# Rescheduling of the Wd split and the Wgu magnitude passes across the attention pairs of the fused cross-attention and MoE kernel

A Trainium2 kernel in raw Bass, reviewed for correctness before it was run.

## The reference

~~~python
import numpy as np
import jax
import jax.numpy as jnp
def _softmax(x, axis=-1):
    return jax.nn.softmax(x, axis=axis)
def _gelu(x):
    return jax.nn.gelu(x, approximate=True)
def _silu(x):
    return jax.nn.silu(x)
def _sigmoid(x):
    return jax.nn.sigmoid(x)
def _layernorm(x, axis=-1, eps=1e-05):
    m = jnp.mean(x, axis=axis, keepdims=True)
    v = jnp.var(x, axis=axis, keepdims=True)
    return (x - m) / jnp.sqrt(v + eps)
def _scatter_add(tgt, idx, src, axis=0):
    return tgt.at[idx].add(src)
def _segment_sum(src, seg, n):
    return jax.ops.segment_sum(src, seg, n)
kernel_name = 'mk_xattn_ffn_d1_seqx_r8_7d4d0a'
def setup_inputs(seed: int=0):
    np.random.seed(seed)
    _w = jnp.asarray
    def _rec_inputs():
        import jax
        import jax.numpy as jnp
        _rk = jax.random.key(seed)
        x = -0.0002928 + 1 * jax.random.normal(jax.random.fold_in(_rk, 1), (32, 128, 128), jnp.float32)
        _lenS = 128 - jax.random.randint(jax.random.fold_in(_rk, 7), (32,), 0, max(1, 128 // 4) + 1, jnp.int32)
        _lenS2 = 128 - jax.random.randint(jax.random.fold_in(_rk, 8), (32,), 0, max(1, 128 // 4) + 1, jnp.int32)
        _ctx_1024P = jax.random.normal(jax.random.fold_in(_rk, 11), (32, 16, 128), jnp.float32)
        _ctx_1024c = jax.random.dirichlet(jax.random.fold_in(_rk, 511), 0.3 * jnp.ones((16,), jnp.float32), (32, 128))
        _ctx_1024t = jnp.einsum('bsk,bkd->bsd', _ctx_1024c, _ctx_1024P)
        _ctx_1024t = _ctx_1024t * jax.lax.rsqrt(jnp.mean(jnp.square(_ctx_1024t)) + 1e-12) * 0.953939
        ctx_1024 = -1.39393e-06 + 0.999914 * (_ctx_1024t + 0.3 * jax.random.normal(jax.random.fold_in(_rk, 611), (32, 128, 128), jnp.float32))
        return (x, ctx_1024)
    x, ctx_1024 = _rec_inputs()
    def _L0_xattn_setup():
        import jax, jax.numpy as jnp
        import numpy as np
        HEADS = 16
        DIM_HEAD = 64
        key = jax.random.key(seed)
        k1, k2, k3, k4 = jax.random.split(key, 4)
        b, sq, skv, dim = (2, 256, 256, 128)
        inner = HEADS * DIM_HEAD
        return {'x_q': jax.random.normal(k1, (b, sq, dim), dtype=jnp.float32), 'x_kv': jax.random.normal(k2, (b, skv, dim), dtype=jnp.float32), 'W_qkv': jax.random.normal(k3, (dim, 3 * inner), dtype=jnp.float32) * dim ** (-0.5), 'W_out': jax.random.normal(k4, (inner, dim), dtype=jnp.float32) * inner ** (-0.5), 'b_out': jnp.zeros((dim,), dtype=jnp.float32)}
    _L0_xattn_all = _L0_xattn_setup()
    _L0_xattn_in = {k: v for k, v in _L0_xattn_all.items() if k in ('W_qkv', 'W_out', 'b_out')}
    del _L0_xattn_all
    def _L0_ffn_setup():
        import jax, jax.numpy as jnp
        import numpy as np
        B, S, H = (1, 128, 128)
        E = 128
        NEXP = 16
        TOPK = 2
        ALPHA = 1.702
        LIMIT = 7.0
        def _moe_forward(x, Wg, bg, Wgu, bgu, Wd, bd):
            b, s, h = x.shape
            xt = x.reshape(-1, h)
            logits = xt @ Wg.T + bg
            top_vals, top_idx = jax.lax.top_k(logits, TOPK)
            rw = jax.nn.softmax(top_vals.astype(jnp.float32), axis=-1).astype(xt.dtype)
            onehot = jax.nn.one_hot(top_idx, NEXP, dtype=xt.dtype)
            cw = jnp.einsum('tk,tke->te', rw, onehot)
            gu = jnp.einsum('th,ehf->tef', xt, Wgu) + bgu[None]
            gate = gu[..., ::2]
            up = gu[..., 1::2]
            gate = jnp.minimum(gate, LIMIT)
            up = jnp.clip(up, -LIMIT, LIMIT)
            glu = gate * jax.nn.sigmoid(gate * ALPHA)
            gated = (up + 1.0) * glu
            out_e = jnp.einsum('tef,efh->teh', gated, Wd) + bd[None]
            out = jnp.einsum('teh,te->th', out_e, cw)
            return out.reshape(b, s, h)
        key = jax.random.key(seed)
        ks = jax.random.split(key, 8)
        hidden_states = jax.random.normal(ks[0], (B, S, H), dtype=jnp.float32)
        Wg = jax.random.normal(ks[1], (NEXP, H), dtype=jnp.float32) / np.sqrt(H)
        bg = jax.random.normal(ks[2], (NEXP,), dtype=jnp.float32) * 0.01
        Wgu = jax.random.normal(ks[3], (NEXP, H, 2 * E), dtype=jnp.float32) / np.sqrt(H)
        bgu = jax.random.normal(ks[4], (NEXP, 2 * E), dtype=jnp.float32) * 0.01
        Wd = jax.random.normal(ks[5], (NEXP, E, H), dtype=jnp.float32) / np.sqrt(E)
        bd = jax.random.normal(ks[6], (NEXP, H), dtype=jnp.float32) * 0.01
        return {'hidden_states': hidden_states, 'Wg': Wg, 'bg': bg, 'Wgu': Wgu, 'bgu': bgu, 'Wd': Wd, 'bd': bd}
    _L0_ffn_all = _L0_ffn_setup()
    _L0_ffn_in = {k: v for k, v in _L0_ffn_all.items() if k in ('Wg', 'bg', 'Wgu', 'bgu', 'Wd', 'bd')}
    del _L0_ffn_all
    return {'x': x, 'ctx_1024': ctx_1024, 'L0_xattn_W_qkv': _L0_xattn_in['W_qkv'], 'L0_xattn_W_out': _L0_xattn_in['W_out'], 'L0_xattn_b_out': _L0_xattn_in['b_out'], 'L0_ffn_Wg': _L0_ffn_in['Wg'], 'L0_ffn_bg': _L0_ffn_in['bg'], 'L0_ffn_Wgu': _L0_ffn_in['Wgu'], 'L0_ffn_bgu': _L0_ffn_in['bgu'], 'L0_ffn_Wd': _L0_ffn_in['Wd'], 'L0_ffn_bd': _L0_ffn_in['bd']}
def reference(x, ctx_1024, L0_xattn_W_qkv, L0_xattn_W_out, L0_xattn_b_out, L0_ffn_Wg, L0_ffn_bg, L0_ffn_Wgu, L0_ffn_bgu, L0_ffn_Wd, L0_ffn_bd):
    import jax
    import jax.numpy as jnp
    def _L0_xattn_ref(x_q, x_kv, W_qkv, W_out, b_out):
        import jax, jax.numpy as jnp
        import numpy as np
        HEADS = 16
        DIM_HEAD = 64
        b, sq, dim = x_q.shape
        skv = x_kv.shape[1]
        inner = HEADS * DIM_HEAD
        scale = DIM_HEAD ** (-0.5)
        qkv = jnp.concatenate([x_q, x_kv], axis=1) @ W_qkv
        q, k, v = jnp.split(qkv, 3, axis=-1)
        q = q[:, :sq].reshape(b, sq, HEADS, DIM_HEAD).transpose(0, 2, 1, 3)
        k = k[:, sq:].reshape(b, skv, HEADS, DIM_HEAD).transpose(0, 2, 1, 3)
        v = v[:, sq:].reshape(b, skv, HEADS, DIM_HEAD).transpose(0, 2, 1, 3)
        dots = jnp.einsum('bhqd,bhkd->bhqk', q, k) * scale
        attn = jax.nn.softmax(dots, axis=-1)
        out = jnp.einsum('bhqk,bhkd->bhqd', attn, v)
        out = out.transpose(0, 2, 1, 3).reshape(b, sq, inner)
        return out @ W_out + b_out
    def _L0_ffn_ref(hidden_states, Wg, bg, Wgu, bgu, Wd, bd):
        import jax, jax.numpy as jnp
        import numpy as np
        B, S, H = (1, 128, 128)
        E = 128
        NEXP = 16
        TOPK = 2
        ALPHA = 1.702
        LIMIT = 7.0
        def _moe_forward(x, Wg, bg, Wgu, bgu, Wd, bd):
            b, s, h = x.shape
            xt = x.reshape(-1, h)
            logits = xt @ Wg.T + bg
            top_vals, top_idx = jax.lax.top_k(logits, TOPK)
            rw = jax.nn.softmax(top_vals.astype(jnp.float32), axis=-1).astype(xt.dtype)
            onehot = jax.nn.one_hot(top_idx, NEXP, dtype=xt.dtype)
            cw = jnp.einsum('tk,tke->te', rw, onehot)
            gu = jnp.einsum('th,ehf->tef', xt, Wgu) + bgu[None]
            gate = gu[..., ::2]
            up = gu[..., 1::2]
            gate = jnp.minimum(gate, LIMIT)
            up = jnp.clip(up, -LIMIT, LIMIT)
            glu = gate * jax.nn.sigmoid(gate * ALPHA)
            gated = (up + 1.0) * glu
            out_e = jnp.einsum('tef,efh->teh', gated, Wd) + bd[None]
            out = jnp.einsum('teh,te->th', out_e, cw)
            return out.reshape(b, s, h)
        return _moe_forward(hidden_states, Wg, bg, Wgu, bgu, Wd, bd)
    x = x + _L0_xattn_ref(_layernorm(x, axis=-1), ctx_1024, L0_xattn_W_qkv, L0_xattn_W_out, L0_xattn_b_out)
    x = x + _L0_ffn_ref(_layernorm(x, axis=-1), L0_ffn_Wg, L0_ffn_bg, L0_ffn_Wgu, L0_ffn_bgu, L0_ffn_Wd, L0_ffn_bd)
    return x
_drawn_inputs = setup_inputs
def setup_inputs(seed=0):
    import zlib
    import numpy as np
    out = dict(_drawn_inputs(seed))
    spreads = {'L0_xattn_b_out': (0.0, 0.1)}
    factors = {'L0_ffn_bgu': 8.0, 'L0_ffn_bd': 8.0}
    for name, (base, spread) in spreads.items():
        noise = np.random.default_rng([zlib.crc32(name.encode()), seed]).standard_normal(out[name].shape)
        drawn = base * np.exp(spread * noise) if base else spread * noise
        out[name] = jnp.asarray(drawn.astype(out[name].dtype))
    for name, factor in factors.items():
        out[name] = (out[name] * factor).astype(out[name].dtype)
    return out
~~~

## The kernel before

This version passed the check below.

Parts that the change does not touch are left out, as marked.

~~~python
from contextlib import ExitStack
import concourse.bass as bass
from concourse import mybir
F32 = mybir.dt.float32
F16 = mybir.dt.float16
I32 = mybir.dt.int32
U32 = mybir.dt.uint32
ALU = mybir.AluOpType
ACT = mybir.ActivationFunctionType
AX = mybir.AxisListType
P = 128
HI, LO = 0, 1
TOP = 16.0
TINY = 1e-30
EPS = 1e-5
ALPHA = 1.702
LIMIT = 7.0
NOWHERE = 1 << 20
def xattn_moe_kernel(nc, x, ctx, W_qkv, W_out, b_out, Wg, bg, Wgu, bgu, Wd, bd, out):
    NB, S, D = x.shape
    INNER = W_out.shape[0]
    NE = Wg.shape[0]
    DH = 64
    NH = INNER // DH
    PAIRS = NB // 2
    QUADS = NH // 4
    STEPS = 2 * QUADS
    ALLQ = PAIRS * STEPS
    TOK = NB * S
    ROOM = TOK + P
    ROW = P + 2
    BLOCKS = 2 * TOK // P + NE
    BPAIRS = BLOCKS // 2
    NBUF = 12
    NZ = 6
    VW = DH + 2
    assert S == P and D == P and NE == 16 and STEPS == 8 and BLOCKS == 80
    places = nc.dram_tensor("places", [NE * ROOM + P, ROW], F32, kind="Internal").ap()
    results = nc.dram_tensor("results", [2 * TOK, D], F32, kind="Internal").ap()
    bias_gu_rows = nc.dram_tensor("bias_gu_rows", [2, 2, NE * P], F16, kind="Internal").ap()
    bias_d_rows = nc.dram_tensor("bias_d_rows", [2, NE * P], F16, kind="Internal").ap()
    es = ExitStack()
    with es:
        def sb(name, shape, dt=F32):
            return es.enter_context(nc.sbuf_tensor(name, shape, dt))
        def sem(name):
            return es.enter_context(nc.semaphore(name))
        banks = [es.enter_context(nc.psum_tensor(f"bank{i}", [P, 512], F32)) for i in range(8)]
# ... lines 49 to 55 left out
        ctx_sb = sb("ctx_sb", [P, NB, D])
        stage = sb("stage", [P, 4096])
        w_qkv = sb("w_qkv", [P, 2, 3 * INNER], F16)
        w_out = sb("w_out", [P, 2, 8, D], F16)
# ... lines 60 to 138 left out
        GROUPS = (BLOCKS + 2 + 5) // 6
# ... lines 140 to 164 left out
        def wait(eng, name, value):
            if not isinstance(value, int) or value > 0:
                eng.wait_ge(s[name], value)
        def wait_alone(eng, name, value):
            wait(eng, name, value)
            if not isinstance(value, int):
                eng.sem_inc(s["carrier"], 1)
        def live(p, r, lag):
            return not isinstance(p, int) or 0 <= p * STEPS + r - lag < ALLQ
        def pair_live(q):
            return not isinstance(q, int) or 0 <= q < PAIRS
        USES = {"YT": -2, "LG": -2, "V0": 1, "V1": 1, "RANK": -2, "PREP": 2, "V2": 1, "V3": 1}
        ORDER = list(USES)
        SPREADS = {(0, "LG"): (2, 1), (1, "RANK"): (3, 2), (PAIRS - 2, "PREP"): (5, 2)}
        def misc_before(p, item):
            if not isinstance(p, int):
                return p * len(ORDER) + (misc_before(2, item) - 2 * len(ORDER))
            before = [(pp, it) for pp in range(p) for it in ORDER]
            before += [(p, it) for it in ORDER[:ORDER.index(item)]]
            return 6 + sum(0 <= pp + USES[it] < PAIRS or (pp, it) in SPREADS for pp, it in before)
        FIRST, LAST = 2, PAIRS - 2
        DIRECT = (1, 4, 6)
        VIA = [t for t in range(8) if t not in DIRECT]
        def copied_before(q, t):
            return (q - 1) * len(VIA) + sum(k < t for k in VIA)
        def direct_before(q, t):
            return (q - 1) * len(DIRECT) + sum(k < t for k in DIRECT)
        def qk_item(par, t, half):
            which, blk = (t % 4) // 2, 4 * (t // 4) + 2 * (t % 2)
            return qk[:, par, which, half, blk:blk + 2, :]
        def over_pairs(eng, body):
            for p in range(PAIRS + 2):
                body(p, p % 2)
        STAGES = 5
        def block_live(q, lag):
            return not isinstance(q, int) or 0 <= q - lag < BPAIRS
        def over_blocks(eng, body):
            for q in range(NBUF):
                body(q, q, 0)
            with eng.Fori(1, BPAIRS // NBUF) as i:
                for u in range(NBUF):
                    body(i * NBUF + u, u, i)
            for q in range(BPAIRS // NBUF * NBUF, BPAIRS + STAGES):
                body(q, q % NBUF, q // NBUF)
        def wait_sent(eng, q, u, i, lag):
            if not isinstance(q, int) or q >= lag:
                eng.wait_ge(z_sent[(u - lag) % NZ], i * (NBUF // NZ * 32) + 32 * ((u - lag) // NZ + 1))
        halves = payload[:, :, :, :, 0:P].bitcast(F16)
        rows_in = stage[:, 0:NBUF * 2 * ROW].rearrange("p (b t w) -> p b t w", b=NBUF, t=2)
        rows16 = rows_in[:, :, :, 0:P].bitcast(F16)
        t_bank = [banks[0][:, :].bitcast(F16), banks[1][:, :].bitcast(F16)]
        gu_bank, ht_bank, d_bank, table_bank = banks[2:4], banks[4:6], banks[6:8], banks[7]
        r_in = ctx_sb[:, 0:NB, :].rearrange("p (u c b) d -> p u c b d", u=4, c=2)
        gu_stage = stage[:, :].rearrange("p (e f c) -> p c e f", e=NE, c=2)
        d_stage = stage[:, 0:NE * D].rearrange("p (e n) -> p e n", e=NE)
        def d_chunk(p, r):
            at = (p - 1) * STEPS + r - 6 if isinstance(p, int) else -1
            return at if 0 <= at < 8 else None
        def gu_chunk(p, r):
            return r if p == PAIRS - 1 else None
        block = es.enter_context(nc.Block())
        DEEP = 4
        CHUNK = DEEP * P
        CHUNKS = TOK // CHUNK
        sorted_rows = places[0:NE * ROOM, :].rearrange("(e r) w -> e r w", e=NE)
        @block.sync
        def _(sp):
            for c in range(3):
                third = slice(c * INNER, (c + 1) * INNER)
                sp.dma_start(stage[:, third], W_qkv[:, third]).then_inc(in_w[c], 16)
            sp.dma_start(x_sb[:, 0:4, :], x[0:4].rearrange("b t d -> t b d")).then_inc(in_x[0], 16)
            for c in range(4):
                sp.wait_ge(in_ctx[c], 16)
            by_head = W_out.rearrange("(h j i c d) n -> h c j i d n", h=2, j=2, i=2, c=2)
            for h in range(2):
                for c in range(2):
                    for i in range(2):
                        at = 3 * INNER + (2 * h + c) * 256
                        sp.dma_start(stage[64 * i:64 * i + 64, at:at + 256].rearrange("d (j n) -> d j n", j=2),
                                     by_head[h, c, :, i].rearrange("j d n -> d j n")).then_inc(s["in_wo"], 16)
            sp.dma_start(x_sb[:, 4:NB, :], x[4:NB].rearrange("b t d -> t b d")).then_inc(in_x[1], 16)
            sp.wait_ge(s["w_lo"], 3)
            sp.dma_start(stage[:, 0:NE * D].rearrange("f (e n) -> f e n", e=NE),
                         Wd.rearrange("e f n -> f e n")).then_inc(s["in_wd"], 16)
            sp.wait_ge(s["wo_lo"], 1)
            sp.wait_ge(s["d_lo"], 8)
            sp.dma_start(stage[:, :].rearrange("h (e n) -> h e n", e=NE),
                         Wgu.rearrange("e h n -> h e n")).then_inc(s["in_wgu"], 16)
            sp.wait_ge(s["blank_ok"], 2)
            for c in range(CHUNKS):
                wait(sp, "cleared", 16 * c)
                if c >= 2:
                    sp.wait_ge(scattered[0], 64 * (c - 1))
                sp.dma_start(sorted_rows[:, c * CHUNK:(c + 1) * CHUNK, :].rearrange("e (p k) w -> p e (k w)", k=DEEP),
                             blank[:, :, :].rearrange("p k w -> p (k w)").unsqueeze(1).to_broadcast([P, NE, DEEP * ROW])
                             ).then_inc(s["cleared"], 16)
            wait(sp, "cleared", 16 * CHUNKS)
            sp.dma_start(sorted_rows[:, TOK:ROOM, :].rearrange("e p w -> p e w"),
                         blank[:, 0, :].unsqueeze(1).to_broadcast([P, NE, ROW])).then_inc(s["cleared"], 16)
            sp.wait_ge(s["bias_half"], 3)
            for half in range(2):
                for c in range(2):
                    sp.dma_start(bias_gu_rows[half, c].rearrange("(k f) -> k f", f=16),
                                 bgu_half[:, half, c, :]).then_inc(s["bias_out"], 16)
                sp.dma_start(bias_d_rows[half].rearrange("(k f) -> k f", f=16), bd_half[:, half, :]).then_inc(s["bias_out"], 16)
            sp.wait_ge(s["bias_out"], 16 * 6)
            sp.wait_ge(s["bias_zero"], 2)
            for half in range(2):
                sp.dma_start(bias_gu[half:half + 1].rearrange("o e (c f) -> o e c f", c=2),
                             bias_gu_rows[half:half + 1].rearrange("o c (e f) -> o e c f", e=NE)).then_inc(s["bias_in"], 16)
                sp.dma_start(bias_d[half:half + 1].rearrange("o e f -> o (e f)"), bias_d_rows[half:half + 1]).then_inc(s["bias_in"], 16)
            sp.dma_start(places[NE * ROOM:NE * ROOM + P, :], blank[:, 0, :]).then_inc(s["blank_in"], 16)
            for par in range(2):
# ... lines 278 to 282 left out
            def load(q, u, i):
                if block_live(q, 0):
                    both = sp.value_load(block_starts[0:1, bass.ds(q, 1)], min_val=0, max_val=1024 * 1024 - 1)
                    wait_sent(sp, q, u, i, NBUF)
                    for t, at in enumerate((both % 1024, both // 1024)):
                        place = nc.s_assert_within(at, 0, NE * ROOM // P, skip_runtime_bounds_check_because="the table holds no other") * P
                        sp.dma_start(rows_in[:, u, t, :], places[bass.ds(place, P), :]).then_inc(block_in[u], 16)
            over_blocks(sp, load)
# ... lines 291 to 299 left out
        def _(act):
# ... lines 301 to 319 left out
            for c in range(3):
                third = slice(c * INNER, (c + 1) * INNER)
                nc.scalar.activation(w_qkv[:, HI, third], stage[:, third], ACT.Copy, scale=scale_to[:, 0:1]).then_inc(s["w_hi"], 1)
                if c == 0:
                    act.wait_ge(s["prep_mm"], 1)
                    nc.scalar.activation(xT[:, 0, HI, :], misc_bank[:, :], ACT.Copy).then_inc(s["prep_hi"], 1)
                    scale_ctx(1)
            def copy_qk(q, par, t):
                wait(act, "qk_mm", q * 8 + t + 1)
                if t in DIRECT:
                    wait(act, "score_mm", q * 8 - 8)
                    nc.scalar.activation(qk_item(par, t, HI).rearrange("p i n -> p (i n)"), qk_bank[:, :],
                                         ACT.Copy).then_inc(s["act_high"], 1)
                else:
                    k = copied_before(q, t)
                    wait(act, "qk_split", k - 1)
# ... lines 336 to 354 left out
            def weights_high(p, r):
                if (p, r) == (0, 2):
                    act.wait_ge(s["scales"], 2)
                    nc.scalar.activation(w_out[:, HI].rearrange("p b n -> p (b n)"), stage[:, 3 * INNER:4096], ACT.Copy,
                                         scale=scale_to[:, 2:3]).then_inc(s["wo_hi"], 1)
                k = d_chunk(p, r)
                if k is not None:
                    two = slice(2 * k, 2 * k + 2)
                    act.wait_ge(s["scales2"], 1)
                    act.wait_ge(s["in_wd"], 16)
                    nc.scalar.activation(w_d[:, HI, two], d_stage[:, two], ACT.Copy, scale=scale_to[:, 3:4]).then_inc(s["d_hi"], 1)
                k = gu_chunk(p, r)
                if k is not None:
                    act.wait_ge(s["scales2"], 2)
                    e4, half = slice(4 * (k % 4), 4 * (k % 4) + 4), k // 4
                    nc.scalar.activation(w_gu[:, HI, e4, half * P:(half + 1) * P], gu_stage[:, half, e4], ACT.Copy,
                                         scale=scale_to[:, 5:6]).then_inc(s["gu_hi"], 1)
            def steps(p, par):
                for r in range(STEPS):
                    n = p * STEPS + r
                    if live(p, r, 6):
                        wait(act, "ot_mm", n - 5)
                        wait(act, "out_mm", n - 7)
                        nc.scalar.activation(oT[:, r % 2, HI, :], ot_bank[:, 0:256], ACT.Copy).then_inc(s["ot_hi"], 1)
                    if live(p, r, 1):
# ... lines 380 to 387 left out
                        last.then_inc(s["exp_ok"], 1)
                    if r == (3 if p >= PAIRS else 5) and pair_live(p - 2):
                        wait(act, "best_ok", p * 2 - 2)
                        wait(act, "wgt2_ok", p - 2)
# ... lines 392 to 400 left out
                    if ORDER[r][0] == "V" and pair_live(p + 1):
                        v_high(p + 1, 1 - par, int(ORDER[r][1]))
                    if r == 1 and pair_live(p + 2):
                        scale_ctx(p + 2)
# ... lines 405 to 417 left out
                    if ORDER[r] == "YT" and pair_live(p - 2):
                        wait(act, "yT_mm", p - 1)
                        nc.scalar.activation(yT[:, :], misc_bank[:, 0:256], ACT.Copy).then_inc(s["misc_free"], 1)
                    if isinstance(p, int):
                        weights_high(p, r)
            over_pairs(act, steps)
# ... lines 424 to 449 left out
        def _(pool):
# ... lines 451 to 464 left out
            def inverse_root(ready, count, mean_var, ve, rs, done, adds):
                wait_alone(pool, ready, count)
                nc.gpsimd.tensor_scalar(ve[:, :], mean_var[:, :, 1], EPS, None, ALU.add).then_inc(s["pool_add"], 1)
                wait(pool, "pool_add", adds)
                nc.gpsimd.tensor_tensor(rs[:, :], ve[:, :], minus_half[:, :], ALU.pow).then_inc(s[done], 1)
# ... lines 470 to 510 left out
            def denominators(q):
                wait(pool, "egap_ok", q * 2 + 2)
                nc.gpsimd.tensor_scalar(denom[:, :], egap[:, :], 1.0, None, ALU.add).then_inc(s["denom_ok"], 1)
            def finish_rows(q):
                wait(pool, "wgt_ok", q + 1)
# ... lines 516 to 519 left out
            def scatter(q, rows):
# ... lines 521 to 525 left out
                for j in rows:
                    for c in range(2):
                        nc.gpsimd.indirect_dma_start(
                            out=places, out_offset=bass.IndirectOffsetOnAxis(ap=slots[:, q % 2, 2 * j + c:2 * j + c + 1], axis=0),
                            in_=payload[:, q % 2, j, c, :], in_offset=None).then_inc(scattered[q % 2], 16)
            def adds_before(p):
                if isinstance(p, int):
                    return 2 + sum((pp + 2 < PAIRS) + (0 <= pp - 1 < PAIRS) for pp in range(p))
                return p * 2 + (adds_before(2) - 4)
            def steps(p, par):
                adds = adds_before(p)
                for r in range(STEPS):
                    if pair_live(p + 1) and r in VIA:
                        split_qk(p + 1, 1 - par, r)
# ... lines 540 to 551 left out
                    if r == 7 and pair_live(p - 1):
                        for j in range(2):
                            wait(pool, "yhalf", p * 2 - 1 + j)
                            nc.gpsimd.tensor_tensor(halves[:, 1 - par, j, :, P:2 * P], y[:, j, :].unsqueeze(1).to_broadcast([P, 2, P]),
                                                    halves[:, 1 - par, j, :, 0:P], ALU.subtract).then_inc(s["ylow"], 1)
                    if r == (3 if p >= PAIRS else 6) and pair_live(p - 2):
                        denominators(p - 2)
                    if r == 4 and p >= PAIRS:
# ... lines 560 to 570 left out
            def send(q, u, i):
                if block_live(q, 5):
                    for t in range(2):
                        wait_alone(pool, "z_ok", q * 2 - 9 + t)
                        to = rows_in[:, (u + NBUF - 5) % NBUF, t, P + 1:ROW].bitcast(U32)
                        nc.gpsimd.indirect_dma_start(
                            out=results, out_offset=bass.IndirectOffsetOnAxis(ap=to, axis=0),
                            in_=z[:, (u - 5) % NZ, t, :], in_offset=None,
                            bounds_check=2 * TOK - 1, oob_is_err=False).then_inc(z_sent[(u - 5) % NZ], 16)
            over_blocks(pool, send)
        @block.vector
        def _(dve):
# ... lines 583 to 590 left out
            parts = [0]
            def part_magnitude(ap):
                nc.vector.tensor_reduce(part_largest[:, parts[0]:parts[0] + 1], ap, AX.X, ALU.max,
                                        apply_absolute_value=True).then_inc(s["part_max"], 1)
                parts[0] += 1
            spreads = [0]
            def row_maxima(bank, n):
# ... lines 598 to 600 left out
                dve.wait_ge(s["row_max_ok"], spreads[0])
                nc.vector.tensor_scalar(diag[0:n, 0:n], ident[0:n, 0:n], row_max[0:n, 0:1], None, ALU.mult).then_inc(s["diag_ok"], 1)
                dve.wait_ge(s["spread_mm"], spreads[0])
            def make_scales(a, b, name):
# ... lines 605 to 628 left out
            for c in range(3):
                dve.wait_ge(in_w[c], 16)
                part_magnitude(stage[:, c * INNER:(c + 1) * INNER])
            dve.wait_ge(in_x[0], 16)
            prep_stats(0)
            for c in range(4):
                dve.wait_ge(in_ctx[c], 16)
                part_magnitude(ctx_sb[:, 8 * c:8 * c + 8, :].rearrange("p b d -> p (b d)"))
            dve.wait_ge(s["part_max"], 7)
            magnitude(0, part_largest[:, 0:3])
# ... lines 639 to 645 left out
            def qkv_low(c):
                third = slice(c * INNER, (c + 1) * INNER)
                dve.wait_ge(s["w_hi"], c + 1)
                nc.vector.scalar_tensor_tensor(out=w_qkv[:, LO, third], in0=stage[:, third], scalar=scale_to[:, 0:1],
                                               in1=w_qkv[:, HI, third], op0=ALU.mult, op1=ALU.subtract).then_inc(s["w_lo"], 1)
            def first_low(t):
# ... lines 652 to 665 left out
            for t in range(4, 8):
                first_low(t)
                if t == 4:
                    link(nc.vector.tensor_tensor(fac[:, 4:5], fac[:, 1:2], scale_from[:, 0:1], ALU.mult))
                    link(nc.vector.tensor_scalar(fac[:, 0:1], fac[:, 4:5], DH ** -0.5, None, ALU.mult))
                    nc.vector.tensor_scalar(fac[:, 2:3], fac[:, 4:5], -DH ** -0.5, None, ALU.mult).then_inc(s["factors"], 1)
                v_low(0, 0, t - 4, first_v_bank[t % 2])
                if t == 5:
# ... lines 674 to 677 left out
                nc.vector.tensor_reduce(top[:, first:first + 1], misc_bank[:, P:P + n], AX.X, ALU.max).then_inc(s["misc_free"], 1)
                dve.wait_ge(s["misc_free"], misc_before(p, item) + 1)
            def with_bias(p, item):
                a = SPREADS[p, item][0]
                largest_of(p, item)
                make_scales(a, a + 1, "scales2")
                dve.wait_ge(s["scales2"], 1 if a == 3 else 2)
            def split(hi, lo, src, scale):
                link(nc.vector.tensor_scalar(hi, src, scale, None, ALU.mult))
                nc.vector.scalar_tensor_tensor(out=lo, in0=src, scalar=scale, in1=hi,
                                               op0=ALU.mult, op1=ALU.subtract).then_inc(s["bias_half"], 1)
            dve.wait_ge(s["in_small"], 16 * 5)
            b_up = bgu_sb[:, :].rearrange("p (f c) -> p f c", c=2)[:, :, 1]
            link(nc.vector.tensor_scalar(b_up, b_up, 1.0, None, ALU.add))
            dve.wait_ge(s["wgT_mm"], 1)
            nc.vector.tensor_copy(wg_T[:, :], out_bank[:, 0:NE]).then_inc(s["wgT_ok"], 1)
            def first_weights(q):
                wait(dve, "denom_ok", q + 1)
                nc.vector.reciprocal(payload[:, q % 2, :, 0, P], denom[:, :]).then_inc(s["wgt_ok"], 1)
            def weight_scales(p, r):
                if (p, r) == (0, ORDER.index("LG")):
                    largest_of(0, "LG")
                    make_scales(2, 3, "scales")
                    dve.wait_ge(s["scales"], 2)
                    link(nc.vector.tensor_tensor(fac[:, 3:4], fac[:, 1:2], scale_from[:, 2:3], ALU.mult))
                if (p, r) == (1, ORDER.index("RANK")):
                    with_bias(1, "RANK")
                    split(bd_half[:, HI, :], bd_half[:, LO, :], bd_sb[:, :], scale_to[:, 3:4])
                if (p, r) == (LAST, ORDER.index("PREP")):
                    with_bias(LAST, "PREP")
                    for c in range(2):
                        split(bgu_half[:, HI, c, :], bgu_half[:, LO, c, :],
                              bgu_sb[:, :].rearrange("p (f c) -> p c f", c=2)[:, c], scale_to[:, 5:6])
            def weights_low(p, r):
                if (p, r) == (0, 0):
                    dve.wait_ge(s["in_wo"], 16 * 8)
                    magnitude(2, stage[:, 3 * INNER:4096])
                if (p, r) == (0, 2):
                    dve.wait_ge(s["wo_hi"], 1)
                    nc.vector.scalar_tensor_tensor(out=w_out[:, LO].rearrange("p b n -> p (b n)"), in0=stage[:, 3 * INNER:4096],
                                                   scalar=scale_to[:, 2:3], in1=w_out[:, HI].rearrange("p b n -> p (b n)"),
                                                   op0=ALU.mult, op1=ALU.subtract).then_inc(s["wo_lo"], 1)
                if p == 0 and r >= 4:
                    dve.wait_ge(s["in_wd"], 16)
                    part_magnitude(stage[:, (r - 4) * 512:(r - 3) * 512])
                if (p, r) == (1, 0):
                    dve.wait_ge(s["part_max"], 11)
                    magnitude(3, part_largest[:, 7:11])
                    magnitude(4, bd_sb[:, :])
                k = d_chunk(p, r)
                if k is not None:
                    two = slice(2 * k, 2 * k + 2)
                    dve.wait_ge(s["d_hi"], k + 1)
                    nc.vector.scalar_tensor_tensor(out=w_d[:, LO, two], in0=d_stage[:, two], scalar=scale_to[:, 3:4], in1=w_d[:, HI, two],
                                                   op0=ALU.mult, op1=ALU.subtract).then_inc(s["d_lo"], 1)
                if p == 3:
                    dve.wait_ge(s["in_wgu"], 16)
                    part_magnitude(stage[:, r * 512:(r + 1) * 512])
                if (p, r) == (4, 0):
                    dve.wait_ge(s["part_max"], 19)
                    magnitude(5, part_largest[:, 11:19])
                    magnitude(6, bgu_sb[:, :])
                k = gu_chunk(p, r)
                if k is not None:
                    e4, half = slice(4 * (k % 4), 4 * (k % 4) + 4), k // 4
                    dve.wait_ge(s["gu_hi"], k + 1)
                    nc.vector.scalar_tensor_tensor(out=w_gu[:, LO, e4, half * P:(half + 1) * P], in0=gu_stage[:, half, e4],
                                                   scalar=scale_to[:, 5:6], in1=w_gu[:, HI, e4, half * P:(half + 1) * P],
                                                   op0=ALU.mult, op1=ALU.subtract).then_inc(s["gu_lo"], 1)
            def steps(p, par):
                for r in range(STEPS):
                    n = p * STEPS + r
                    if live(p, r, 6):
                        wait(dve, "ot_hi", n - 5)
                        nc.vector.tensor_tensor(oT[:, r % 2, LO, :], ot_bank[:, 0:256], oT[:, r % 2, HI, :],
                                                ALU.subtract).then_inc(s["ot_lo"], 1)
                    if live(p, r, 0):
                        wait(dve, "score_mm", n + 1)
                        nc.vector.tensor_reduce(qmax[:, r % 2, :], score_bank[r % 2][:, :].rearrange("p (h k) -> p h k", h=4),
                                                AX.X, ALU.max).then_inc(s["qmax_ok"], 1)
                    if r in (2, 6) and pair_live(p - 1):
                        j = r // 4
                        wait(dve, "out_mm", p * 8 - 4 + 4 * j)
                        wait(dve, "x_bias", p * 2)
                        row = x_sb[:, p * 2 - 2 + j, :]
                        nc.vector.scalar_tensor_tensor(out=row, in0=out_bank[:, 0:P], scalar=fac[:, 3:4], in1=row,
                                                       op0=ALU.mult, op1=ALU.add).then_inc(s["x1_ok"], 1)
                    if r == 2 and pair_live(p - 2):
                        wait_alone(dve, "misc_free", misc_before(p, "V0"))
                        wait(dve, "egap_ok", p * 2 - 4)
                        for j in range(2):
                            nc.vector.max(best[:, j, :], logits[:, j, :]).then_inc(s["best_ok"], 1)
                    if r == 6 and pair_live(p - 1):
                        for j in range(2):
                            wait_alone(dve, "x1_ok", p * 2 - 1 + j)
                            nc.vector.bn_stats(stats2[:, j, :], x_sb[:, p * 2 - 2 + j, :]).then_inc(s["stat2"], 1)
                    if live(p, r, 2):
                        wait(dve, "pt_hi", n - 1)
                        nc.vector.tensor_tensor(pT[:, r % 2, LO, :], pt_bank[:, :], pT[:, r % 2, HI, :],
                                                ALU.subtract).then_inc(s["pt_lo"], 1)
                    weight_scales(p, r)
                    if live(p, r, 3):
                        wait(dve, "pv_mm", n - 2)
                        nc.vector.reciprocal(rsum[:, :], o_bank[:, 0:4 * (DH + 1)].rearrange("p (h w) -> p h w", h=4)[:, :, DH]).then_inc(s["rsum_ok"], 1)
                    if pair_live(p + 1) and r in DIRECT:
                        wait(dve, "act_high", direct_before(p + 1, r) + 1)
                        nc.vector.tensor_tensor(qk_item(1 - par, r, LO), qk_bank[:, :].rearrange("p (i n) -> p i n", i=2),
                                                qk_item(1 - par, r, HI), ALU.subtract).then_inc(s["act_split"], 1)
                    if ORDER[r][0] == "V" and pair_live(p + 1):
                        v_low(p + 1, 1 - par, int(ORDER[r][1]))
                    if r == 0 and pair_live(p + 2):
                        if isinstance(p, int) and p == 0:
                            dve.wait_ge(in_x[1], 16)
                        prep_stats(p + 2)
# ... lines 792 to 833 left out
                    if r == 7 and pair_live(p - 1):
                        if not isinstance(p, int) or p > 2:
                            dve.wait_ge(scattered[1 - par], (p - 2 + par) * 32)
                        for j in range(2):
# ... lines 838 to 843 left out
                    if ORDER[r] == "LG" and pair_live(p - 2):
                        wait(dve, "lg_mm", p - 1)
                        nc.vector.tensor_tensor(logits[:, :, :], misc_bank[:, 0:2 * NE].rearrange("p (j e) -> p j e", j=2),
                                                bg_bc[:, :].unsqueeze(1).to_broadcast([P, 2, NE]), ALU.add).then_inc(s["misc_free"], 1)
                    if isinstance(p, int):
                        weights_low(p, r)
            over_pairs(dve, steps)
# ... lines 851 to 853 left out
            link(nc.vector.scalar_tensor_tensor(out=counts, in0=expert_no[:, :], scalar=-float(ROOM), in1=final, op0=ALU.mult, op1=ALU.add))
            link(nc.vector.tensor_scalar(blocks_i[:, :], counts, float(P - 1), None, ALU.add))
            link(nc.vector.tensor_scalar(blocks_i[:, :], blocks_i[:, :], 7, None, ALU.logical_shift_right))
            link(nc.vector.tensor_copy(blocks, blocks_i[:, :]))
            link(nc.vector.memset(first, 1.0))
            link(nc.vector.tensor_tensor_scan(upto, first, blocks, 0.0, ALU.mult, ALU.add))
            link(nc.vector.tensor_scalar(passed, upto, part_no[:, 0:1], None, ALU.is_le))
            link(nc.vector.tensor_tensor(mine, passed, blocks, ALU.mult))
            link(nc.vector.tensor_reduce(table_f[:, 0:1], passed, AX.X, ALU.add))
            link(nc.vector.tensor_reduce(table_f[:, 2:3], mine, AX.X, ALU.add))
            link(nc.vector.tensor_tensor(table_f[:, 3:4], part_no[:, :], table_f[:, 2:3], ALU.subtract))
            link(nc.vector.scalar_tensor_tensor(out=table_f[:, 1:2], in0=table_f[:, 0:1], scalar=float(ROOM // P), in1=table_f[:, 3:4],
                                                op0=ALU.mult, op1=ALU.add))
            link(nc.vector.tensor_scalar(table_f[:, 1:2], table_f[:, 1:2], float(NE * ROOM // P), None, ALU.min))
            nc.vector.tensor_scalar(table_f[:, 0:1], table_f[:, 0:1], float(NE - 1), None, ALU.min).then_inc(s["table_cols"], 1)
            dve.wait_ge(s["table_mm"], 1)
            starts = table_bank[0:1, P:2 * P].rearrange("o (b t) -> o b t", t=2)
# ... lines 871 to 911 left out
        def _(pe):
            def three(dst, a_hi, a_lo, b_hi, b_lo, start=True, stop=True):
                nc.tensor.matmul(dst, a_hi, b_hi, start=start, stop=False)
                nc.tensor.matmul(dst, a_hi, b_lo, start=False, stop=False)
                return nc.tensor.matmul(dst, a_lo, b_hi, start=False, stop=stop)
            def prep(q, bank=misc_bank):
                wait(pe, "xhat_ok", q * 2 + 2)
# ... lines 919 to 923 left out
            def project_qk(q, par, t, bank=qk_bank):
# ... lines 925 to 930 left out
                elif (t - 1) % 8 in DIRECT:
                    wait(pe, "act_split", direct_before(q, t))
                else:
                    wait(pe, "qk_copied", copied_before(q, t))
                for i in range(2):
# ... lines 936 to 975 left out
            def steps(p, par):
                for r in range(STEPS):
                    if isinstance(p, int) and (p, r) == (1, 0):
                        pe.wait_ge(s["wgT_ok"], 1)
                    n = p * STEPS + r
                    if live(p, r, 0):
                        if r in (0, 2):
                            if p == 0:
                                wait(pe, "first_split", 4 + 2 * r)
                            else:
                                wait(pe, "qk_split", copied_before(p, 4 + 2 * r))
                                wait(pe, "act_split", direct_before(p, 4 + 2 * r))
# ... lines 988 to 996 left out
                    item = ORDER[r]
                    if isinstance(p, int) and (p, item) in SPREADS:
                        wait(pe, "misc_free", misc_before(p, item))
                        spread(misc_bank, *SPREADS[p, item])
                    elif pair_live(p + USES[item]):
                        wait(pe, "misc_free", misc_before(p, item))
                        if item[0] == "V":
                            project_v(1 - par, int(item[1]))
                        elif item == "PREP":
                            prep(p + 2)
                        elif item == "RANK":
                            wait(pe, "chosen_ok", p - 1)
                            c0, c1 = chosen16[:, 0, :], chosen16[:, 1, :]
                            nc.tensor.matmul(misc_bank[:, 0:NE], before16[:, :], c0, start=True, stop=True)
                            for at, first in ((NE, before16), (2 * NE, ones16)):
                                nc.tensor.matmul(misc_bank[:, at:at + NE], first[:, :], c1, start=True, stop=False)
                                last = nc.tensor.matmul(misc_bank[:, at:at + NE], ones16[:, :], c0, start=False, stop=True)
                            last.then_inc(s["rank_mm"], 1)
                        elif item == "YT":
# ... lines 1016 to 1018 left out
                            last.then_inc(s["yT_mm"], 1)
                        else:
                            for j in range(2):
                                last = nc.tensor.matmul(misc_bank[:, j * NE:(j + 1) * NE], yT[:, j * P:(j + 1) * P], wg_T[:, :],
                                                        start=True, stop=True)
                            last.then_inc(s["lg_mm"], 1)
                    if live(p, r, 3):
                        vp = par if r >= 3 else 1 - par
                        rr = (r - 3) % STEPS
                        j, half, odd = rr // 4, (rr // 2) % 2, rr % 2
                        wait(pe, "pt_lo", n - 2)
                        wait(pe, "o_ok", n - 3)
                        if r == 3 and isinstance(p, int) and p < 2:
                            wait(pe, "misc_free", 6 if p == 0 else misc_before(0, "V3") + 1)
                        for k in range(4):
                            head, tok = 8 * half + 2 * k + odd, slice(k * P, k * P + P)
# ... lines 1035 to 1043 left out
                    if live(p, r, 6):
                        wait(pe, "ot_lo", n - 5)
                        if isinstance(p, int) and (p, r) == (0, 6):
                            pe.wait_ge(s["wo_lo"], 1)
                        if r % 4 == 2:
# ... lines 1049 to 1066 left out
            def plus_bias(dst, a_hi, a_lo, b_hi, b_lo, bias):
                nc.tensor.matmul(dst, ones16[:, :], bias, start=True, stop=False)
                return three(dst, a_hi, a_lo, b_hi, b_lo, start=False)
            known = {}
            def load_experts(v, i):
# ... lines 1072 to 1075 left out
            def experts_of(v):
                g, at = (v + 1) // 3, 2 * ((v + 1) % 3)
                return known[g][at:at + 2]
            def expert_steps(q, u, i):
                if u == 0:
# ... lines 1081 to 1083 left out
                if block_live(q, 0):
                    pe.wait_ge(block_in[u], i * 32 + 32)
                    wait(pe, "t_ok", q - 1)
                    for t in range(2):
                        for h in range(2):
                            at = (2 * t + h) * P
                            last = nc.tensor.transpose(t_bank[u % 2][:, at:at + P], rows16[:, u, t, h * P:(h + 1) * P], ident16[:, :])
                    last.then_inc(s["t_mm"], 1)
                    if isinstance(q, int) and q < 4:
                        fill(ht_bank[0], (14, 2, 2, 2)[q])
                if block_live(q, 1):
# ... lines 1095 to 1122 left out
_INS = ["x", "ctx_1024", "L0_xattn_W_qkv", "L0_xattn_W_out", "L0_xattn_b_out", "L0_ffn_Wg", "L0_ffn_bg",
        "L0_ffn_Wgu", "L0_ffn_bgu", "L0_ffn_Wd", "L0_ffn_bd"]
def kernel(**inputs):
# ... lines 1126 to 1131 left out
    for name in _INS:
        a = _np.ascontiguousarray(inputs[name])
        arrays[f"in_{name}_dram"] = a
        args.append(nc.dram_tensor(f"in_{name}_dram", a.shape, _mybir.dt.from_np(a.dtype), kind="ExternalInput").ap())
    shape = inputs["x"].shape
    args.append(nc.dram_tensor("out_0_dram", shape, _mybir.dt.float32, kind="ExternalOutput").ap())
    xattn_moe_kernel(nc, *args)
    r = _run(nc, [arrays], core_ids=[0])
    return r.results[0]["out_0_dram"]
~~~

## The change

The change thins out weight preparation that was packed into consecutive attention steps. The eight chunks that split Wd into high and low halves move from one per step, pair 1 step 6 to pair 2 step 5, to two per pair over pairs 2 to 5. The eight partial maxima over Wgu move from pair 3 to two per pair over pairs 6 to 9, and the final magnitude moves to pair 10. ScalarE and VectorE then carry less extra work in any one pair, and the scales are still ready well before the Wgu split in the last pair.

~~~diff
--- before.py
+++ after.py
@@ -217,10 +217,9 @@
         r_in = ctx_sb[:, 0:NB, :].rearrange("p (u c b) d -> p u c b d", u=4, c=2)
         gu_stage = stage[:, :].rearrange("p (e f c) -> p c e f", e=NE, c=2)
         d_stage = stage[:, 0:NE * D].rearrange("p (e n) -> p e n", e=NE)
         def d_chunk(p, r):
-            at = (p - 1) * STEPS + r - 6 if isinstance(p, int) else -1
-            return at if 0 <= at < 8 else None
+            return 2 * (p - 2) + r // 4 if 2 <= p < 6 and r in (1, 5) else None
         def gu_chunk(p, r):
             return r if p == PAIRS - 1 else None
         block = es.enter_context(nc.Block())
         DEEP = 4
@@ -729,12 +728,13 @@
                     two = slice(2 * k, 2 * k + 2)
                     dve.wait_ge(s["d_hi"], k + 1)
                     nc.vector.scalar_tensor_tensor(out=w_d[:, LO, two], in0=d_stage[:, two], scalar=scale_to[:, 3:4], in1=w_d[:, HI, two],
                                                    op0=ALU.mult, op1=ALU.subtract).then_inc(s["d_lo"], 1)
-                if p == 3:
+                if 6 <= p < 10 and r in (1, 5):
                     dve.wait_ge(s["in_wgu"], 16)
-                    part_magnitude(stage[:, r * 512:(r + 1) * 512])
-                if (p, r) == (4, 0):
+                    at = 2 * (p - 6) + r // 4
+                    part_magnitude(stage[:, at * 512:(at + 1) * 512])
+                if (p, r) == (10, 0):
                     dve.wait_ge(s["part_max"], 19)
                     magnitude(5, part_largest[:, 11:19])
                     magnitude(6, bgu_sb[:, :])
                 k = gu_chunk(p, r)
~~~

## The check

The check is the build for the chip, then a run in the instruction-level simulator with its race detector on. The run must end, and the outputs must be finite and agree with the reference within bounds. The ways it can end:

A. it passes
B. a data race: two accesses to the same memory (SBUF, PSUM or DRAM) that nothing orders, a PSUM bank conflict among them
C. a semaphore race: a wait that different increments can meet, or an increment or clear that is not ordered with a wait and can change what the wait sees
D. deadlock or hang: instructions wait on each other for ever, whether the build finds the cycle, the simulator stops, or the run times out
E. NaN or inf turns up in an output or on the way
F. wrong values: finite, but they differ from the reference by more than the check allows
G. a read of memory that was never written or still holds another tile's data, or an access out of bounds
H. the build refuses the kernel: no space, an operand or instruction that the hardware rules do not allow, or a check of the builder such as low-precision accumulation
I. the chip stops the program with an error

## The review, before the run

**Chunk coverage.** `2 * (p - 2) + r // 4` with p in 2..5 and r in (1, 5) gives k = 0..7, each once and in order. `over_pairs` passes only Python ints, so dropping the `isinstance` test is safe. The Wgu index `2 * (p - 6) + r // 4` also gives 0..7, and `at * 512` stays within the 4096 columns of `stage`.

**ScalarE against VectorE.** ScalarE writes `w_d[:, HI, two]` and increments `d_hi`; VectorE waits `d_hi >= k + 1` at the same (p, r). Steps (2, 1) and (2, 5) already held chunks before the change, so this pairing adds no new cycle at those two. `scales2 >= 1` comes from pair 1 step 4, before the first chunk at (2, 1).

**Magnitudes.** `part_max` reaches 3 + 4 + 4 = 11, then 19 at (9, 5). The wait for 19 is at (10, 0). The PE spread that uses columns 5 and 6 is at pair 14 step 5, and the Wgu split is in pair 15. This is safe.

**Reuse of `stage`.** Wgu overwrites Wd only after `sp.wait_ge(s["d_lo"], 8)`. VectorE's eighth subtraction itself follows ScalarE's eighth read. This is safe as a write-after-read.

**What else hangs on `d_lo`.** This is the place that deserves the least trust. The sync queue is one in-order stream. After `sp.wait_ge(s["d_lo"], 8)` it issues the Wgu load, waits `blank_ok`, and only then issues the clears of `places` that increment `cleared`. No clear, not even chunk 0, can be issued before `d_lo` is 8. Formerly that was VectorE step (2, 5); now it is step (5, 5).

The Pool scatters write rows of the same `places` regions, so a clear must land before the scatters that use its rows. The lines of `scatter` that hold its waits are not shown. The old version passed with the race detector on, so a wait on `cleared` must stand on the path to the scatter. Pair 0 needs chunk 0, the first ranks of each expert.

VectorE in turn depends on the scatters. At r == 7 it executes `dve.wait_ge(scattered[1 - par], (p - 2 + par) * 32)` for p > 2, because `payload` has two buffers. At p = 3, par = 1, this is `scattered[0] >= 64`. Four indirect DMAs of 16 make 64, which is exactly pair 0. So VectorE cannot leave step (3, 7) until pair 0 is scattered.

By then VectorE has run at most the chunks at (2, 1), (2, 5), (3, 1) and (3, 5), so `d_lo` is at most 4. The ring closes:
- The sync queue waits for `d_lo` = 8, which VectorE supplies at (5, 5).
- VectorE waits at (3, 7) for `scattered[0]` = 64, which Pool supplies.
- Pool's scatter of pair 0 waits for `cleared`, which the sync queue supplies after its `d_lo` wait.

Pool also issues `split_qk` in the same stream, so a Pool blocked on the scatter stops PE through `qk_split`, possibly before VectorE reaches (3, 7). The Trainium skill's architecture overview says each engine has its own instruction stream and that engines synchronise only through semaphores, so nothing reorders the sync queue to break the ring.

The old schedule escaped because `d_lo` reached 8 at (2, 5), before `denominators(0)` at Pool step (2, 6) and before the wait at (3, 7).

**The remaining doubt** is the hidden wait in `scatter`. If it did not exist, clears and scatters would be unordered, which would be a race or lost rows, and the old version should not have passed.

**Numerics, shapes, space.** The arithmetic, operands and allocations are unchanged; only the steps move.

Chances: A 0.03, B 0.03, C 0.01, D 0.90, E 0.005, F 0.015, G 0.005, H 0.003, I 0.002.
Forecast: D

## The result

The version deadlocked.

~~~text
DeadlockException: Deadlock detected!
simulate(): machine quiescent with 29 timeline(s) still parked — deadlock:
  core 0 I-10398: parked on DeviceAcquire { device: Engine { engine: PE, component: WAIT_STAGE }, role: OTHER, parts: DeviceParts { mask: 65535, mode: 0 } }
  core 0 I-10398: parked on SemWait { wait: SyncWait { sync_type: semaphore, id: 146, ant_name: Some("s_qk_copied"), wait_mode: sem_ge_imm, wait_value: Some(19), wait_reg: None }, receive_overhead_ns: 29 }
  core 0 I-10399: parked on DeviceAcquire { device: Engine { engine: PE, component: WAIT_STAGE }, role: OTHER, parts: DeviceParts { mask: 65535, mode: 0 } }
  core 0 I-10400: parked on DeviceAcquire { device: Engine { engine: PE, component: WAIT_STAGE }, role: OTHER, parts: DeviceParts { mask: 65535, mode: 0 } }
  core 0 I-10401: parked on DeviceAcquire { device: Engine { engine: PE, component: WAIT_STAGE }, role: OTHER, parts: DeviceParts { mask: 65535, mode: 0 } }
  core 0 I-10402: parked on DeviceAcquire { device: Engine { engine: PE, component: WAIT_STAGE }, role: OTHER, parts: DeviceParts { mask: 65535, mode: 0 } }
  core 0 I-10403: parked on DeviceAcquire { device: Engine { engine: PE, component: WAIT_STAGE }, role: OTHER, parts: DeviceParts { mask: 65535, mode: 0 } }
  core 0 I-10405: parked on DeviceAcquire { device: Engine { engine: PE, component: WAIT_STAGE }, role: OTHER, parts: DeviceParts { mask: 65535, mode: 0 } }
  core 0 I-10406: parked on DeviceAcquire { device: Engine { engine: PE, component: WAIT_STAGE }, role: OTHER, parts: DeviceParts { mask: 65535, mode: 0 } }
  core 0 I-1613: parked on SemWait { wait: SyncWait { sync_type: semaphore, id: 152, ant_name: Some("s_qk_split"), wait_mode: sem_ge_imm, wait_value: Some(17), wait_reg: None }, receive_overhead_ns: 8 }
  core 0 I-1615: parked on DeviceAcquire { device: Engine { engine: Activation, component: WAIT_STAGE }, role: OTHER, parts: DeviceParts { mask: 65535, mode: 0 } }
  core 0 I-1617: parked on DeviceAcquire { device: Engine { engine: Activation, component: WAIT_STAGE }, role: OTHER, parts: DeviceParts { mask: 65535, mode: 0 } }
  core 0 I-4305: parked on SemWait { wait: SyncWait { sync_type: semaphore, id: 198, ant_name: Some("s_cleared"), wait_mode: sem_ge_imm, wait_value: Some(16), wait_reg: None }, receive_overhead_ns: 8 }
  core 0 I-6223: parked on SemWait { wait: SyncWait { sync_type: semaphore, id: 144, ant_name: Some("s_prep_hi"), wait_mode: sem_ge_imm, wait_value: Some(6), wait_reg: None }, receive_overhead_ns: 7 }
[cut]
~~~

## The repair

A later version passed the same check. Against the failing version:

~~~diff
--- before.py
+++ after.py
@@ -239,30 +239,31 @@
                 for c in range(2):
                     for i in range(2):
                         at = 3 * INNER + (2 * h + c) * 256
                         sp.dma_start(stage[64 * i:64 * i + 64, at:at + 256].rearrange("d (j n) -> d j n", j=2),
                                      by_head[h, c, :, i].rearrange("j d n -> d j n")).then_inc(s["in_wo"], 16)
             sp.dma_start(x_sb[:, 4:NB, :], x[4:NB].rearrange("b t d -> t b d")).then_inc(in_x[1], 16)
             sp.wait_ge(s["w_lo"], 3)
             sp.dma_start(stage[:, 0:NE * D].rearrange("f (e n) -> f e n", e=NE),
                          Wd.rearrange("e f n -> f e n")).then_inc(s["in_wd"], 16)
-            sp.wait_ge(s["wo_lo"], 1)
-            sp.wait_ge(s["d_lo"], 8)
-            sp.dma_start(stage[:, :].rearrange("h (e n) -> h e n", e=NE),
-                         Wgu.rearrange("e h n -> h e n")).then_inc(s["in_wgu"], 16)
             sp.wait_ge(s["blank_ok"], 2)
             for c in range(CHUNKS):
                 wait(sp, "cleared", 16 * c)
                 if c >= 2:
                     sp.wait_ge(scattered[0], 64 * (c - 1))
                 sp.dma_start(sorted_rows[:, c * CHUNK:(c + 1) * CHUNK, :].rearrange("e (p k) w -> p e (k w)", k=DEEP),
                              blank[:, :, :].rearrange("p k w -> p (k w)").unsqueeze(1).to_broadcast([P, NE, DEEP * ROW])
                              ).then_inc(s["cleared"], 16)
+                if c == 3:
+                    sp.wait_ge(s["wo_lo"], 1)
+                    sp.wait_ge(s["d_lo"], 8)
+                    sp.dma_start(stage[:, :].rearrange("h (e n) -> h e n", e=NE),
+                                 Wgu.rearrange("e h n -> h e n")).then_inc(s["in_wgu"], 16)
             wait(sp, "cleared", 16 * CHUNKS)
             sp.dma_start(sorted_rows[:, TOK:ROOM, :].rearrange("e p w -> p e w"),
                          blank[:, 0, :].unsqueeze(1).to_broadcast([P, NE, ROW])).then_inc(s["cleared"], 16)
             sp.wait_ge(s["bias_half"], 3)
             for half in range(2):
                 for c in range(2):
                     sp.dma_start(bias_gu_rows[half, c].rearrange("(k f) -> k f", f=16),
                                  bgu_half[:, half, c, :]).then_inc(s["bias_out"], 16)
                 sp.dma_start(bias_d_rows[half].rearrange("(k f) -> k f", f=16), bd_half[:, half, :]).then_inc(s["bias_out"], 16)
@@ -723,23 +724,23 @@
                     dve.wait_ge(s["part_max"], 11)
                     magnitude(3, part_largest[:, 7:11])
                     magnitude(4, bd_sb[:, :])
                 k = d_chunk(p, r)
                 if k is not None:
                     two = slice(2 * k, 2 * k + 2)
                     dve.wait_ge(s["d_hi"], k + 1)
                     nc.vector.scalar_tensor_tensor(out=w_d[:, LO, two], in0=d_stage[:, two], scalar=scale_to[:, 3:4], in1=w_d[:, HI, two],
                                                    op0=ALU.mult, op1=ALU.subtract).then_inc(s["d_lo"], 1)
-                if 6 <= p < 10 and r in (1, 5):
+                if 7 <= p < 11 and r in (1, 5):
                     dve.wait_ge(s["in_wgu"], 16)
-                    at = 2 * (p - 6) + r // 4
+                    at = 2 * (p - 7) + r // 4
                     part_magnitude(stage[:, at * 512:(at + 1) * 512])
-                if (p, r) == (10, 0):
+                if (p, r) == (11, 0):
                     dve.wait_ge(s["part_max"], 19)
                     magnitude(5, part_largest[:, 11:19])
                     magnitude(6, bgu_sb[:, :])
                 k = gu_chunk(p, r)
                 if k is not None:
                     e4, half = slice(4 * (k % 4), 4 * (k % 4) + 4), k // 4
                     dve.wait_ge(s["gu_hi"], k + 1)
                     nc.vector.scalar_tensor_tensor(out=w_gu[:, LO, e4, half * P:(half + 1) * P], in0=gu_stage[:, half, e4],
                                                    scalar=scale_to[:, 5:6], in1=w_gu[:, HI, e4, half * P:(half + 1) * P],
~~~

## Which parts matter

Each of these was run through the same check:

- only the part of the repair at lines 248 to 251 (from `sp.wait_ge(s["wo_lo"], 1)`) of the failing version: deadlocked, as before
- only the part of the repair at lines 260 to 260 (from `wait(sp, "cleared", 16 * CHUNKS)`) of the failing version: deadlocked, as before
- only the part of the repair at lines 732 to 736 (from `if 6 <= p < 10 and r in (1, 5):`) of the failing version: deadlocked, as before
- the repair without its part at lines 248 to 251 (from `sp.wait_ge(s["wo_lo"], 1)`) of the failing version: deadlocked, as before
- the repair without its part at lines 260 to 260 (from `wait(sp, "cleared", 16 * CHUNKS)`) of the failing version: deadlocked, as before
- the repair without its part at lines 732 to 736 (from `if 6 <= p < 10 and r in (1, 5):`) of the failing version: passed the check

## Why

The fault is the new `d_chunk`, taken together with the order of the sync queue.

**Code order of holders and waiters**
- The sync queue issues the Wd load, then `sp.wait_ge(s["wo_lo"], 1)`, then `sp.wait_ge(s["d_lo"], 8)`, then the Wgu load. Only after that does it reach the loop whose DMAs increment `cleared`. No clear can be issued before `d_lo` is 8.
- VectorE makes one `d_lo` increment per chunk. Before the change the eighth was at pair 2, step 5. With `2 * (p - 2) + r // 4` it is at pair 5, step 5.
- Pool runs `denominators(0)` at pair 2, step 6. The scatter of pair 0 follows and must find its rows cleared.

**The ring in the message**
- I-4305 waits for `s_cleared` 16. The one printed wait with that value is the sync queue's at c = 1. It stands behind clear 0, which would reach 16 by itself once issued. The waiter is therefore Pool's scatter, whose wait is in lines left out.
- I-1613 waits for `s_qk_split` 17. The printed PE waits on it take values 5(p-1)+3 or 5p, never 17. `wait(act, "qk_split", k - 1)` gives k = 18, which is q = 4, t = 5. ScalarE is thus stopped in the copies for pair 4, which belong to pair 3's steps. Pool, held at the scatter, does not make the 17th split.
- PE (I-10398) waits for `s_qk_copied` 19, which fits q = 4, t = 6. It stands behind ScalarE's next copy.
- I-6223 waits for `s_prep_hi` 6, an increment that ScalarE makes. By instruction numbers it is VectorE, which cannot have left pair 3: its step (3, 7) waits for `scattered[0]` 64, and no scatter has been issued.
- VectorE has therefore done at most the chunks at (2, 1), (2, 5), (3, 1) and (3, 5). `d_lo` is at most 4, the sync queue stays at 8, and Pool's wait never ends.

**The repair**
Lines 248 to 251 and the insertion before line 260 are one move. They take the two waits and the Wgu load out of the path to clears 0 to 3 and put them after clear c = 3.

Clears 0 to 3 cover 4 × 512 = 2048 ranks per expert. That is pairs 0 to 7 at 256 tokens a pair, so VectorE can reach (5, 5) without needing any of the clears that still stand behind `d_lo`. Clear 3 waits for `scattered[0]` 128, the scatters of pairs 0 and 2, which need only earlier clears.

This cures the fault. The cycle is gone, and Wgu still overwrites `stage` only after `wo_lo` and `d_lo` are complete.

The runs agree:
- Adding the later copy while keeping the early waits deadlocked, because the early `d_lo` wait remains.
- Removing the early block without the insertion deadlocked as well. By the code, `in_wgu` is then never incremented, and VectorE stops at the first `dve.wait_ge(s["in_wgu"], 16)`.

Lines 732 to 736, which move the Wgu maxima one pair later, have nothing to do with it. The repair without them passed. The wait on `in_wgu` orders the reads at either place.

**Not settled**
The message is cut before any `d_lo` wait of the sync queue, and Pool's wait line is left out. The parked lists of the partial runs are not shown. Placing the Wgu load after some clear other than c = 3 was not run.

## On a chip

A chip would hang too: this is a cycle of semaphore waits in the program itself, and no timing breaks it. The Trainium skill's page on debugging hangs lists an unsatisfiable set of semaphore waits as a usual cause of a kernel hang, so the run would be expected to end in an execution timeout (not run).

## The review in hindsight

The review was right. The deciding step was to ask what else stands behind `d_lo` in the sync queue: "No clear, not even chunk 0, can be issued before `d_lo` is 8", set beside the move of the eighth chunk from (2, 5) to (5, 5). It also inferred the wait in the left-out part of `scatter`, and the message confirms a wait for `s_cleared` 16.

One detail is not spelled out. The review closes the ring at VectorE's wait on `scattered[0]` at (3, 7), and says a blocked Pool "stops PE through `qk_split`", possibly earlier. The message shows the earlier closure, with ScalarE between Pool and PE. ScalarE is the engine parked on `qk_split`, at 17, PE is parked on `qk_copied`, and a wait for `prep_hi` 6 fits VectorE. The printed lines `wait(act, "qk_split", k - 1)` and `wait(pe, "qk_copied", copied_before(q, t))` give the part of that path through ScalarE and PE without a run. The bound of four chunks and the letter stand either way.

## What to carry to other kernels

When work that increments a semaphore is moved later, find every wait on that semaphore and read on down the waiter's queue. Everything behind the wait can be delayed too, including DMAs with no data link to the moved work. Then count how far each engine can get before it needs one of those later DMAs. A load that waits for a late event belongs behind the DMAs that other engines need sooner; check that none of those DMAs waits in turn for work that needs the load. Such a move needs both halves: here each half alone deadlocked.
